# A change to a kernel

A Trainium2 kernel in raw Bass. Each change is traced through the code before it is run; then its result is given, and at the end why.

## The inputs

From the reference program:

~~~python
kernel_name = 'mk_prb_d2_jaxref_r8_5f08c1'
~~~

The reference program's inputs, by name, type and shape:

~~~text
L0_attn_x: float32 [1, 2048, 256]
L0_attn_Wqk: float32 [256, 256]
L0_attn_bqk: float32 [256]
L0_attn_Wv: float32 [256, 256]
L0_attn_bv: float32 [256]
L0_attn_Wu: float32 [256, 256]
L0_attn_bu: float32 [256]
L0_attn_Wo: float32 [256, 256]
L0_attn_bo: float32 [256]
L0_attn_ln_g: float32 [256]
L0_attn_ln_b: float32 [256]
L0_ffn_router_weight: float32 [8, 256]
L0_ffn_sh_gate: float32 [1024, 256]
L0_ffn_sh_up: float32 [1024, 256]
L0_ffn_sh_down: float32 [256, 1024]
L0_ffn_r_gate: float32 [128, 256]
L0_ffn_r_up: float32 [128, 256]
L0_ffn_r_down: float32 [256, 128]
L1_attn_W_q: float32 [256, 256]
L1_attn_W_dkv: float32 [64, 256]
L1_attn_W_uk: float32 [256, 64]
L1_attn_W_uv: float32 [256, 64]
L1_attn_W_o_w: float32 [256, 256]
L1_attn_W_o_b: float32 [256]
L1_ffn_gate_w: float32 [704, 256]
L1_ffn_up_w: float32 [704, 256]
L1_ffn_down_w: float32 [256, 704]
L1_ffn_gate_s: float32 [704]
L1_ffn_up_s: float32 [704]
L1_ffn_down_s: float32 [256]
~~~

## The kernel

This version passes the check below. Parts that the changes do not touch are left out, as marked.

~~~python
from contextlib import ExitStack
import concourse.bass as bass
from concourse import mybir
F32 = mybir.dt.float32
F32R = mybir.dt.float32r
BF16 = mybir.dt.bfloat16
ALU = mybir.AluOpType
ACT = mybir.ActivationFunctionType
AX_X = mybir.AxisListType.X
P = 128
T = 2048
D = 256
HEADS = 16
DH = D // HEADS
BLK = 512
NB = T // BLK
TPB = BLK // P
KD = D // P
INTER = 1024
MS = INTER // P
M0 = MS + 1
NR = 8
LAT = 64
M1 = 6
EPS = 1e-5
PAIRS = HEADS // 2
STACK = 3 * DH
QK_SCALE = 1.0 / DH ** 0.5
HI, LO = 0, 1
PASSES = ((HI, HI), (HI, LO), (LO, HI))
NEG = -1e30
RIGHT = "right"
LEADS, LAG = (8, 10, 12, 16), 3
STAGED = 16 * 6
NSTK = 4
RAW1 = KD * 512 + KD * 264 + KD * D + 2 * KD * M0 * P + M0 * D
RAW2 = KD * D + KD * 2 * LAT + 2 * D + 2 * KD * M1 * P + M1 * D + KD * D
def tally(plan, signals):
    count, table = {}, {}
    for step in plan:
        for name, n in signals[step[0]]:
            count[name] = count.get(name, 0) + n
            table[name, step] = count[name]
    return table
def stage1_plan():
    plan = [("ln", 0), ("w", 0), ("w", 1), ("T", 0, 0), ("T", 0, 1), ("wp", 2), ("proj", 0), ("w", 3), ("proj", 1),
            ("proj", 2), ("w", 4), ("proj", 3), ("w", 5), ("xb", 0)]
    for b in range(NB):
        for i in range(TPB):
            if b:
                plan.append(("proj", TPB * b + i))
            plan += [("ffn", b, 2 * i), ("ffn", b, 2 * i + 1)]
            if i == 1 and b + 1 < NB:
                plan += [("ln", b + 1), ("xb", b + 1)]
        if b + 1 < NB:
            plan += [("T", b + 1, 0), ("ffn", b, MS), ("comb", b), ("kv", b), ("T", b + 1, 1)]
            plan += [("down", TPB * b + i) for i in range(TPB)]
    b = NB - 1
    plan.remove(("ffn", b, 2 * TPB - 1))
    plan += [("kv", b), ("ffn", b, 2 * TPB - 1), ("kvx",), ("qT", 0, 0), ("ffn", b, MS), ("comb", b), ("qT", 0, 1)]
    plan += [("out", 0, 0), ("out", 0, 1)] + [("down", TPB * b + i) for i in range(3)]
    plan += [("oT", 0, 0), ("down", T // P - 1), ("oT", 0, 1), ("wo", 0, 0), ("wo", 0, 1), ("ln2", 0), ("into2",)]
    return plan
SIGNALS1 = {
    "into2": [("ones_set", 2), ("vv_set", 2)], "into3": [("slot_zero", 5)], "spare": [("slot_zero", 5)],
    "w": [("w_hi", 1), ("w_lo", 1)],
    "wp": [("w_hi", 1), ("wp_lo", 1)],
    "ln": [("stats", TPB), ("aggr", TPB), ("vareps", 1), ("rstd", 1), ("ln_done", TPB)],
    "xb": [("xb_done", 1)],
    "T": [("T_done", 1), ("T_hi", 1), ("T_lo", 1)],
    "proj": [("proj_done", 1), ("z_done", 2), ("top_done", 1), ("zrelu", 1), ("act_z", 2), ("q_done", 1), ("zt", 1), ("quv", 2)],
    "ffn": [("gu_done", 1), ("tanh_done", 1), ("w_done", 1), ("h_raw", 1), ("h_hi", 1), ("h_lo", 1)],
    "kv": [("kv_done", 1)],
    "comb": [("gap", 1), ("egap", 1), ("comb_step", 3)],
    "down": [("down_done", 1), ("routed", 1), ("res_done", 1)],
}
def stage2_plan():
    def chain(b):
        return {"qT": [("qT", b, 0)], "qT'": [("qT", b, 1)], "out": [("out", b, 0)], "out'": [("out", b, 1)],
                "oT": [("oT", b, 0)], "oT'": [("oT", b, 1)], "wo": [("wo", b, 0)],
                "wo'": [("wo", b, 1), ("ln2", b), ("xb2", b)], "xT": [("xT", b, 0)], "xT'": [("xT", b, 1)]}
    plan = [("xb2", 0), ("xT", 0, 0), ("w2", 0), ("xT", 0, 1), ("w2", 1), ("w2", 2), ("w2", 3), ("w2s",), ("w2p", 5), ("w2", 4)]
    for b in range(NB):
        nxt = chain(b + 1) if b + 1 < NB else dict.fromkeys(chain(0), [])
        plan += [("q", b, 0)] + nxt["qT"]
        if b == 0:
            plan += [("w2d",), ("w2", 6), ("w2p", 7)]
        plan += [("f1", b, 0), ("q", b, 1), ("st", b, 0)] + nxt["qT'"]
        plan += [("f1", b, 1), ("c", b)] + nxt["out"] + nxt["out'"]
        if b == NB - 1:
            plan += [("spare",), ("ld", 0, 0), ("ld", 0, 1)]
        plan += [("f1", b, 2), ("v", b, 0), ("f1", b, 3), ("k", b, 0)] + nxt["oT"] + [("f1", b, 4), ("k", b, 1)]
        plan += [("st", b, 1)] + nxt["oT'"] + [("f1", b, 5)] + nxt["wo"] + nxt["wo'"] + [("v", b, 1), ("d1", b, 0)]
        plan += nxt["xT"] + [("d1", b, 1)] + nxt["xT'"]
    return plan
# ... lines 96 to 117 left out
def stage3_plan():
    steps = [(j, p) for j in range(NB) for p in range(PAIRS)]
    maxima, ends, begins, turn = [], [], [], []
    for n, s in enumerate(steps):
        begins.append(len(maxima))
        if n < NSTK:
            maxima.append(("ld", *s))
        for n, unit in enumerate((i, c, e) for i in range(TPB) for c in range(s[0] + 1) for e in range(2)):
            maxima.append(("mx", *s, *unit))
            if n == 3:
                maxima += turn
        turn = [("mt", *s)]
        maxima.append(("mr", *s))
        ends.append(len(maxima) + 6)
    maxima += turn
    plan, done, products, extras = [], 0, [], []
    for n, s in enumerate(steps):
        count = TPB * (s[0] + 1)
        for kt in range(count):
            after = ends[n + 1] - ends[n] if n + 1 < len(steps) else 0
            goal = min(len(maxima), ends[n] + LEADS[s[0]] + kt * after // count)
            if n + NSTK < len(steps):
                goal = min(goal, begins[n + NSTK])
            goal = max(done, goal)
            half = max((done + goal) // 2, min(goal, ends[n]))
            plan += maxima[done:half]
            plan.append(("sxd" if kt >= TPB * s[0] else "sx", *s, kt))
            if kt == count - 1 and n + NSTK < len(steps):
                plan.append(("ld", *steps[n + NSTK]))
            plan += maxima[half:goal]
            done = goal
            products.append(("pv", *s, kt))
            if len(products) > LAG:
                step = products.pop(0)
                plan.append(step)
                if step[3] == TPB * (step[1] + 1) - 1:
                    plan.append(("cx", *step[1:3]))
                    extras.append(("ct", *step[1:3]))
                    if step[2] == PAIRS - 1:
                        extras += [(kind, step[1], i) for i in range(TPB) for kind in ("fa", "fb")]
                elif extras:
                    plan.append(extras.pop(0))
    plan += products + extras
    plan += [("cx", *steps[-1]), ("ct", *steps[-1])] + [(k, NB - 1, i) for i in range(TPB) for k in ("fa", "fb")]
    return plan
def whole_plan():
    plan2, plan3 = stage2_plan(), stage3_plan()
    loads = [s for s in plan3 if s[0] == "ld" and s[1] == 0 and s[2] < NSTK]
    first = ("sxd", 0, 0, 0)
    plan3 = [s for s in plan3 if s not in loads and s != first]
    cut = plan3.index(("mx", 0, 2, 0, 0, 0))
    head, plan3 = plan3[:cut], plan3[cut:]
    b = NB - 1
    take = lambda n: [head.pop(0) for _ in range(min(n, len(head)))]
    plan = []
    for s in plan2:
        if s == ("d1", b, 1):
            plan.append(first)
        plan.append(s)
        if s in (("f1", b, 3), ("k", b, 0), ("f1", b, 4), ("k", b, 1), ("f1", b, 5)):
            plan += take(4)
        if s == ("v", b, 1):
            plan += take(len(head))
    return stage1_plan() + plan + [("into3",)] + loads[2:] + plan3
SIGNALS3 = {
    "ld": [],
    "mx": [("mx_done", 1), ("mx_red", 1)],
    "mr": [("m_all", 1)],
    "mt": [("m_turned", 1), ("m_neg", 1)],
    "sx": [("s_done", 1), ("p_exp", 1)],
    "sxd": [("s_done", 1), ("p_exp", 1), ("p_masked", 1)],
    "pv": [("pv_done", 1)],
    "cx": [("cx_out", 1)],
    "ct": [("cx_turned", 1), ("cx_rden", 1), ("cx_norm", 2)],
    "fa": [("fin_turned", 1), ("fin_hi", 1), ("fin_lo", 1)],
    "fb": [("fin_done", 1), ("fin_sum", 1)],
}
def build(nc, A, out):
    plan3 = stage3_plan()
    plan = whole_plan()
    at = tally(plan, {**SIGNALS1, **SIGNALS2, **SIGNALS3})
    def before(step, kinds, n=1):
        where = plan.index(step) if step else len(plan)
        for s in reversed(plan[:where]):
            if s[0] in kinds:
                n -= 1
                if n == 0:
                    return s
        return None
    ctx = ExitStack()
    with ctx:
        def sb(name, shape, dt=F32, scope=ctx, side=None):
            return scope.enter_context(nc.sbuf_tensor(name, shape, dt, side=side))
        x = sb("x_res", [P, T // P, D])
        ident = sb("ident", [P, P])
# ... lines 213 to 251 left out
        s23 = ExitStack()
        vv = sb("vv", [P, T // P, HEADS, 32], F32, s23)
        wo1 = sb("wo1", [P, 2, KD, D], F32R, s23)
# ... lines 255 to 276 left out
        s2.close()
        s12.close()
        early = ExitStack()
        ks01 = sb("ks01", [P, 2, T], F32R, early, RIGHT)
        qs02 = sb("qs02", [P, 3, 2, BLK], F32R, early, RIGHT)
        cmask = sb("cmask", [P, BLK], F32, early, RIGHT)
        junk = sb("junk", [P, 2, BLK], BF16, early, RIGHT)
        mT = sb("mT", [2 * TPB, 2, P], F32R, early, RIGHT)
        mxp = sb("mxp", [P, 2, 2 * TPB, NB], F32, early, RIGHT)
        mall = sb("mall", [P, 2, 2 * TPB], F32, early, RIGHT)
        pr = sb("pr", [P, 4, 2, BLK], F32, early, RIGHT)
        ks23 = sb("ks23", [P, 2, T], F32R, s23)
        qs3 = sb("qs3", [P, 2, BLK], F32R, s23)
        ks = [ks01[:, 0, :], ks01[:, 1, :], ks23[:, 0, :], ks23[:, 1, :]]
        qs = [qs02[:, 0], qs02[:, 1], qs02[:, 2], qs3[:]]
        cxT = sb("cxT", [P, 2, 2 * P], F32, s23)
        rden = sb("rden", [P, 2, 2, 4], F32, s23)
        cx = sb("cx", [P, 2, TPB, D], F32, s23)
        fT = sb("fT", [P, 2, KD, P], F32R, s23)
        yo = sb("yo", [P, 2, D], F32, s23)
        s23.close()
        early.close()
        bank = [ctx.enter_context(nc.psum_tensor(f"bank{i}", [P, 512], F32)) for i in range(4)]
        pairA = ctx.enter_context(nc.psum_tensor("pairA", [P, 2, 512], F32))
        pairB = ctx.enter_context(nc.psum_tensor("pairB", [P, 2, 512], F32))
        gu = [pairA, pairB]
        scr_q = nc.dram_tensor("scr_q", [HEADS, STACK + 1, T], F32, kind="Internal").ap()
        scr_k = nc.dram_tensor("scr_k", [HEADS, STACK + 1, T], F32, kind="Internal").ap()
        names = {n for sig in (SIGNALS1, SIGNALS2, SIGNALS3) for v in sig.values() for n, _ in v}
        names |= {"x_first", "x_rest", "z_bias_in", "qv_in", "gate_up_in", "down_in", "const_in", "mhalf_set",
                  "small2_in", "large2_in", "vec2_in", "ones_set", "ones_stored", "vv_set", "cmask_in", "ident_in", "slot_zero"}
        names |= {f"staged{b}{which}" for b in range(NB) for which in range(2)}
        names |= {f"stack_in{i}" for i in range(NSTK)} | {f"{n}{i}" for n in ("m_row", "fin_stored") for i in range(2)}
        S = {n: ctx.enter_context(nc.semaphore(n)) for n in sorted(names)}
        def wait(eng, name, step):
            eng.wait_ge(S[name], at[name, step])
        def wait_stacks(eng, j, p):
            s = j * PAIRS + p
            eng.wait_ge(S[f"stack_in{s % NSTK}"], 64 * (s // NSTK + 1))
        def wait_row(eng, s):
            eng.wait_ge(S[f"m_row{s % 2}"], 32 * (s // 2 + 1))
        def last(kind):
            return before(None, (kind,))
        def stage1_over(eng):
            for name, kinds in (("down_done", "down"), ("kv_done", "kv"), ("res_done", "down"), ("h_hi", "ffn"),
                                ("h_lo", "ffn"), ("act_z", "proj"), ("quv", "proj"), ("q_done", "proj"), ("egap", "comb")):
                wait(eng, name, last(kinds))
        def stage2_over(eng):
            for name, kinds in (("nat_done", "d1"), ("nat_free", "d1"), ("col_lo", "k"), ("T2_hi", "xT"), ("T2_lo", "xT"),
                                ("h2_hi", "f1"), ("h2_lo", "f1"), ("o_gate", "out")):
                wait(eng, name, last(kinds))
            for which in range(2):
                eng.wait_ge(S[f"staged{NB - 1}{which}"], STAGED)
        def product(pe, out, lhsT, rhs, n, start=True, stop=True):
            steps = [(k, a, b) for k in range(n) for a, b in PASSES]
            for i, (k, a, b) in enumerate(steps):
                mm = pe.matmul(out, lhsT(a, k), rhs(b, k), start=start and i == 0, stop=stop and i == len(steps) - 1)
            return mm
        def tiles(i, w=P):
            return slice(i * w, (i + 1) * w)
        def landing(raw, shapes):
            at, views = 0, []
            for k, n in shapes:
                views.append(raw[:, at:at + k * n].rearrange("p (k n) -> p k n", k=k))
                at += k * n
            return views
        split1 = [wqv, wur, wg, wup, wdn, wo0]
        raw1v = landing(raw1, [(t.shape[2], t.shape[3]) for t in split1])
        scale1 = [1.0, 1.0, 1.0, 1.0, 0.5, 1.0]
        source1 = ["w_qv", "w_ur", "w_gate", "w_up", "w_down", "w_o"]
        arrived1 = [("qv_in", 32)] * 2 + [("gate_up_in", 32)] * 2 + [("down_in", 32)] * 2
        split2 = [wq1, wc1, wk1, wv1, wg1, wu1, wd1, wo1]
        raw2v = landing(raw2, [(KD, D), (KD, 2 * LAT), (1, D), (1, D), (KD, M1 * P), (KD, M1 * P), (M1, D), (KD, D)])
        arrived2 = [("small2_in", 64)] * 4 + [("large2_in", 64)] * 4
        source2 = ["w_q1", "w_c1", "w_k1", "w_v1", "w_gate1", "w_up1", "w_down1", "w_o1"]
        def halves2(i):
            if i in (2, 3):
                return raw2v[i][0:LAT, 0, :], split2[i][:, HI, :], split2[i][:, LO, :]
            return raw2v[i], split2[i][:, HI], split2[i][:, LO]
        bank_kv, bank_T, bank_n = bank[0], bank[1], bank[2:4]
        shared_free = {"T": "T_lo", "qT": "T2_lo", "oT": "T2_lo", "xT": "T2_lo",
                       "mt": "m_neg", "ct": "cx_norm", "fa": "fin_lo", "fb": "fin_sum"}
        nat_free = {"proj": "z_done", "down": "res_done", "out": "nat_free", "wo": "nat_free", "v": "nat_free",
                    "d1": "nat_free", "mx": "mx_red"}
        turn_of = {"down": "down_done", "mx": "mx_done"}
        def nat_bank(step):
            return None if step[0] == "proj" else (at[turn_of.get(step[0], "nat_done"), step] - 1) % 2
        nat_users = {}
        holder = [None, None]
        for s in plan:
            if s[0] in nat_free:
                mine = (0, 1) if nat_bank(s) is None else (nat_bank(s),)
                nat_users[s] = [h for i, h in enumerate(holder) if i in mine and h]
                for i in mine:
                    holder[i] = s
        def wait_nat(pe, step):
            for user in nat_users[step]:
                wait(pe, nat_free[user[0]], user)
        def wait_shared(pe, step):
            prev = before(step, tuple(shared_free))
            if prev:
                wait(pe, shared_free[prev[0]], prev)
        block = ctx.enter_context(nc.Block())
        @block.sync
        def _(sp):
# ... lines 382 to 408 left out
            for step in plan:
# ... lines 410 to 417 left out
                elif step[0] == "ld":
# ... lines 419 to 426 left out
                        sp.dma_start(cmask[:], A["causal"]).then_inc(S["cmask_in"], 16)
                    if s < NSTK:
                        sp.wait_ge(S["slot_zero"], (2, 4, 6, 10)[s])
                    else:
                        jj, pp = divmod(s - NSTK, PAIRS)
                        wait(sp, "s_done", ("sxd", jj, pp, TPB * (jj + 1) - 1))
                    for e in range(2):
                        sp.dma_start(ks[s % NSTK][64 * e:64 * e + STACK + 1, 0:(j + 1) * BLK].bitcast(F32),
                                     scr_k[2 * p + e, :, 0:(j + 1) * BLK]).then_inc(S[f"stack_in{s % NSTK}"], 16)
                        sp.dma_start(qs[s % NSTK][64 * e:64 * e + STACK + 1, e, :].bitcast(F32),
                                     scr_q[2 * p + e, :, tiles(j, BLK)]).then_inc(S[f"stack_in{s % NSTK}"], 16)
                elif step[0] == "mt":
                    _, j, p = step
                    s = j * PAIRS + p
                    wait(sp, "m_neg", step)
                    for e in range(2):
                        sp.dma_start(qs[s % NSTK][64 * e + STACK:64 * e + STACK + 1, e, :].bitcast(F32),
                                     mT[TPB * e:TPB * (e + 1), s % 2, :].bitcast(F32)).then_inc(S[f"m_row{s % 2}"], 16)
                elif step[0] == "fb":
                    _, j, i = step
                    wait(sp, "fin_sum", step)
                    sp.dma_start(out_v[:, TPB * j + i, :], yo[:, i % 2, :]).then_inc(S[f"fin_stored{i % 2}"], 16)
            for parity in range(2):
                sp.wait_ge(S[f"fin_stored{parity}"], 16 * (T // P // 2))
        @block.tensor
        def _(pe):
            def turn(psum, src, i):
                return pe.transpose(psum, src, ident[:])
            pe.wait_ge(S["ident_in"], 16)
            scores = 0
            for step in plan:
                kind = step[0]
                if kind == "into2":
                    stage1_over(pe)
                elif kind == "into3":
                    stage2_over(pe)
                    wait(pe, "w2p_lo", ("w2p", 7))
# ... lines 464 to 470 left out
                elif kind == "proj":
# ... lines 472 to 478 left out
                    product(pe, bank_n[0][:], lhs, lambda a, k: wqv[:, a, k, :], KD)
                    product(pe, bank_n[1][:, 0:264], lhs, lambda a, k: wur[:, a, k, :], KD).then_inc(S["proj_done"], 1)
                elif kind == "ffn":
                    _, b, m = step
# ... lines 483 to 486 left out
                    if f >= 2:
                        wait(pe, "h_raw", ("ffn", *divmod(f - 2, M0)))
                    rhs = lambda a, k: xT1[:, a, k, :]
                    product(pe, gu[f % 2][:, 0, :], lambda a, k: wg[:, a, k, tiles(m)], rhs, KD)
                    product(pe, gu[f % 2][:, 1, :], lambda a, k: wup[:, a, k, tiles(m)], rhs, KD).then_inc(S["gu_done"], 1)
                elif kind == "kv":
                    b = step[1]
                    for i in range(TPB):
                        n = TPB * b + i
                        wait(pe, "quv", ("proj", n))
                        wait(pe, "q_done", ("proj", n))
                        for hf in range(2):
                            mm = pe.matmul(bank_kv[:, tiles(hf)], qn[:, n, tiles(hf)], vn[:, b % 2, i, tiles(hf)],
                                           start=(n == 0 and hf == 0), stop=(n == T // P - 1), skip_group_check=True)
                    mm.then_inc(S["kv_done"], 1)
                elif kind == "down":
                    n = step[1]
                    b, i = divmod(n, TPB)
                    wait(pe, "h_lo", ("ffn", b, MS))
                    wait_nat(pe, step)
                    if n == 0:
# ... lines 508 to 510 left out
                    product(pe, o[:, D:], lambda a, m: hT1[:, a, MS, tiles(i)], lambda a, m: wdn[:, a, MS, :], 1)\
                        .then_inc(S["down_done"], 1)
                elif kind in ("qT", "oT", "xT"):
                    _, b, k = step
# ... lines 515 to 520 left out
                        src = qn[:, TPB * b + i, tiles(k)] if kind == "qT" else on[:, i, tiles(k)]
                        mm = turn(bank_T[:, tiles(i)], src, i)
                    mm.then_inc(S["T2_done"], 1)
                elif kind in ("out", "wo", "v", "d1"):
# ... lines 525 to 527 left out
                    if kind == "out":
                        wait(pe, "kv_lo", ("kvx",))
                        wait(pe, "T2_lo", ("qT", b, 1))
                    if kind == "wo":
                        wait(pe, "T2_lo", ("oT", b, 1))
# ... lines 533 to 555 left out
                elif kind in ("q", "c", "k"):
                    b = step[1]
                    prev = before(step, ("q", "c", "k"))
                    if prev:
                        wait(pe, "col_lo", prev)
                    else:
                        wait(pe, "kv_raw", ("kvx",))
                    rhs = lambda a, k: xT2[:, a, k, :]
                    if kind == "q":
# ... lines 565 to 588 left out
                elif kind == "mx":
# ... lines 590 to 594 left out
                    pe.matmul(bank_n[nat_bank(step)][:, 0:w], qs[slot][:, e, tiles(i)], ks[slot][:, c * BLK:c * BLK + w],
                              start=True, stop=True).then_inc(S["mx_done"], 1)
                elif kind == "mt":
                    _, j, p = step
# ... lines 599 to 616 left out
                elif kind == "pv":
# ... lines 618 to 620 left out
                    off = max(0, kt - TPB * j) * P
                    wait(pe, "p_masked" if own[0] == "sxd" else "p_exp", own)
                    if kt == 0 and (j or p):
                        wait(pe, "cx_out", before(step, ("cx",)))
                    elif kt == 0:
                        wait(pe, "col_lo", last("k"))
                        wait(pe, "nat_free", last("v"))
                    todo = [(e, hf) for hf in range(2) for e in range(2) if off < (hf + 1) * 2 * P]
                    for e, hf in todo:
                        lo = max(off, hf * 2 * P)
                        c = 2 * e + hf
                        mm = pe.matmul(bank[0][32 * c:32 * c + 32, lo - hf * 2 * P:2 * P], vv[:, kt, 2 * p + e, :],
                                       pr[:, g % 4, e, lo:(hf + 1) * 2 * P], start=(kt == 0),
                                       stop=(kt == TPB * j + 2 * hf + 1))
                    mm.then_inc(S["pv_done"], 1)
                elif kind == "ct":
                    _, j, p = step
                    wait(pe, "cx_out", ("cx", j, p))
                    wait_shared(pe, step)
                    for t in range(2):
                        mm = pe.transpose(bank[1][:, tiles(t)], cxT[:, p % 2, tiles(t)], ident[:])
                    mm.then_inc(S["cx_turned"], 1)
                elif kind == "fa":
                    _, j, i = step
                    wait(pe, "cx_norm", ("ct", j, PAIRS - 1))
                    wait_shared(pe, step)
                    for k in range(KD):
                        mm = pe.transpose(bank[1][:, tiles(k)], cx[:, j % 2, i, tiles(k)], ident[:])
                    mm.then_inc(S["fin_turned"], 1)
                elif kind == "fb":
                    _, j, i = step
                    wait(pe, "fin_lo", ("fa", j, i))
                    wait_shared(pe, step)
                    product(pe, bank[1][:, 0:D], lambda a, k: fT[:, a, k, :], lambda a, k: wo1[:, a, k, :], KD)\
                        .then_inc(S["fin_done"], 1)
        @block.scalar
        def _(act):
            for step in plan:
                kind = step[0]
                if kind == "into2":
                    stage1_over(act)
                elif kind == "into3":
                    stage2_over(act)
                elif kind in ("w", "wp"):
                    i = step[1]
                    act.wait_ge(S[arrived1[i][0]], arrived1[i][1])
                    act.activation(split1[i][:, HI], raw1v[i], ACT.Copy, scale=scale1[i]).then_inc(S["w_hi"], 1)
                elif kind == "T":
                    _, b, k = step
                    wait(act, "T_done", step)
                    if b:
                        wait(act, "gu_done", ("ffn", b - 1, MS))
                    act.activation(xT1[:, HI, k, :], bank_T[:], ACT.Copy).then_inc(S["T_hi"], 1)
                elif kind == "proj":
                    n = step[1]
                    wait(act, "z_done", step)
                    if n >= 2:
                        wait(act, "quv", ("proj", n - 2))
                        wait(act, "q_done", ("proj", n - 2))
                    act.activation(ez[:, n % 2, :], z[:, n % 2, 0:D], ACT.Exp).then_inc(S["act_z"], 1)
                    act.activation(tz[:, n % 2, :], z[:, n % 2, D:3 * D], ACT.Tanh, scale=0.5).then_inc(S["act_z"], 1)
                elif kind == "ffn":
# ... lines 683 to 685 left out
                    if f >= 2:
                        wait(act, "h_raw", ("ffn", *divmod(f - 2, M0)))
                    act.activation(tg1[:, f % 2, :], gu[f % 2][:, 0, :], ACT.Tanh, scale=0.5).then_inc(S["tanh_done"], 1)
                    wait(act, "h_raw", step)
# ... lines 690 to 692 left out
                    if b:
                        wait(act, "down_done", ("down", TPB * b - 1))
                    act.activation(hT1[:, HI, m, :], hr1[:, f % 2, :], ACT.Copy).then_inc(S["h_hi"], 1)
                elif kind == "comb":
                    b = step[1]
                    wait(act, "gap", step)
                    act.activation(gate[:, 1, tiles(b, TPB)], gate[:, 0, tiles(b, TPB)], ACT.Exp).then_inc(S["egap"], 1)
                elif kind in ("w2", "w2p"):
                    raw, hi, lo = halves2(step[1])
                    act.wait_ge(S[arrived2[step[1]][0]], arrived2[step[1]][1])
                    if step[1] == 6:
                        wait(act, "down_scaled", ("w2d",))
                    act.activation(hi, raw, ACT.Copy).then_inc(S["w2_hi"], 1)
                elif kind == "kvx":
                    wait(act, "kv_raw", step)
                    act.activation(kvb[:, HI], kvr[:], ACT.Copy).then_inc(S["kv_hi"], 1)
                elif kind in ("qT", "oT", "xT"):
                    _, b, k = step
                    wait(act, "T2_done", step)
                    if kind == "qT" and b == 0:
                        wait(act, "proj_done", last("proj"))
                    to = xT2 if kind == "xT" else qT2
                    act.activation(to[:, HI, k, :], bank_T[:], ACT.Copy).then_inc(S["T2_hi"], 1)
                elif kind in ("q", "k"):
                    _, b, hf = step
                    wait(act, "col_done", step)
                    prev = before(step, ("st",))
                    if prev:
                        act.wait_ge(S["staged{}{}".format(*prev[1:])], STAGED)
                    elif hf == 0:
                        wait(act, "w2_lo", ("w2", 4))
                    act.activation(qks[:, HI, hf, :], bank[0][:], ACT.Copy).then_inc(S["col_hi"], 1)
                elif kind == "c":
                    wait(act, "col_done", step)
                    act.activation(cT[0:LAT, HI, :], bank[0][0:LAT, :], ACT.Copy).then_inc(S["col_hi"], 1)
                elif kind == "f1":
                    _, b, m = step
# ... lines 730 to 741 left out
                    if b:
                        wait(act, "nat_done", ("d1", b - 1, 1))
                    act.activation(hT2[:, HI, m, :], hr2[:, f % 2, :], ACT.Copy).then_inc(S["h2_hi"], 1)
                elif kind == "mt":
                    _, j, p = step
                    s = j * PAIRS + p
                    if s == 0:
                        wait(act, "nat_free", last("out"))
                    wait(act, "m_turned", step)
                    if s >= 2:
# ... lines 752 to 754 left out
                elif kind in ("sx", "sxd"):
# ... lines 756 to 758 left out
                    wait(act, "s_done", step)
                    if g == 0:
                        wait(act, "nat_free", last("wo"))
                        wait(act, "nat_done", last("wo"))
                    if g >= 4:
                        act.wait_ge(S["pv_done"], g - 3)
                    act.activation(pr[:, g % 4, :, off:], gu[g % 2][:, :, off:], ACT.Exp, scale=QK_SCALE)\
                        .then_inc(S["p_exp"], 1)
                elif kind == "cx":
                    _, j, p = step
                    wait(act, "pv_done", ("pv", j, p, TPB * (j + 1) - 1))
                    s = j * PAIRS + p
                    if s >= 2:
                        wait(act, "cx_turned", ("ct", *divmod(s - 2, PAIRS)))
                    act.activation(cxT[:, p % 2, :], bank[0][:, 0:2 * P], ACT.Copy).then_inc(S["cx_out"], 1)
                elif kind == "fa":
                    _, j, i = step
                    wait(act, "fin_turned", step)
                    prev = before(step, ("fb",))
                    if prev:
                        wait(act, "fin_done", prev)
                    act.activation(fT[:, HI], bank[1][:, 0:D].rearrange("p (k t) -> p k t", k=KD), ACT.Copy)\
                        .then_inc(S["fin_hi"], 1)
        @block.vector
        def _(dve):
            def normalise(which, source, to, count, sems, waits):
                stats, aggr, eps, rs, done = sems
                for i in range(count):
                    dve.bn_stats(stat[:, which, i, :], source(i)).then_inc(S[stats], 1)
                dve.wait_ge(S[stats], waits[stats])
                for i in range(count):
                    dve.bn_aggr(mvar[:, which, i, :], stat[:, which, i, :]).then_inc(S[aggr], 1)
                dve.wait_ge(S[aggr], waits[aggr])
                dve.tensor_scalar(veps[:, which, 0:count], mvar[:, which, 0:count, 1], EPS, None, ALU.add)\
                    .then_inc(S[eps], 1)
                dve.wait_ge(S[rs], waits[rs])
                for i in range(count):
                    dve.tensor_scalar(to(i), source(i), mvar[:, which, i, 0:1], rstd[:, which, i:i + 1],
                                      ALU.subtract, ALU.mult).then_inc(S[done[i]], 1)
            def normalise_gain(source, to, gain, bias, count, sems, waits):
# ... lines 799 to 804 left out
                dve.wait_ge(S[aggr], waits[aggr])
                dve.tensor_scalar(veps[:, 1, 0:count], mvar[:, 1, 0:count, 1], EPS, None, ALU.add).then_inc(S[eps], 1)
                for i in range(count):
                    dve.scalar_tensor_tensor(to(i), source(i), mvar[:, 1, i, 0:1], gain, ALU.subtract, ALU.mult)\
# ... lines 809 to 812 left out
                for i in range(count):
                    dve.scalar_tensor_tensor(to(i), to(i), rstd[:, 1, i:i + 1], bias, ALU.mult, ALU.add)\
                        .then_inc(S[done], 1)
            def low(out, raw, hi, sem, scale=1.0):
                if scale == 1.0:
                    dve.tensor_tensor(out, raw, hi, ALU.subtract).then_inc(S[sem], 1)
                else:
                    dve.scalar_tensor_tensor(out, raw, scale, hi, ALU.mult, ALU.subtract).then_inc(S[sem], 1)
            for step in plan:
# ... lines 822 to 845 left out
                elif kind == "proj":
# ... lines 847 to 850 left out
                    if n >= 2:
                        wait(dve, "quv", ("proj", n - 2))
                        wait(dve, "q_done", ("proj", n - 2))
                    dve.tensor_tensor(z[:, n % 2, 0:512], bank_n[0][:], bias_z[:, 0:512], ALU.add).then_inc(S["z_done"], 1)
                    dve.tensor_tensor(z[:, n % 2, 512:776], bank_n[1][:, 0:264], bias_z[:, 512:776], ALU.add)\
                        .then_inc(S["z_done"], 1)
# ... lines 857 to 864 left out
                elif kind == "ffn":
# ... lines 866 to 868 left out
                    dve.scalar_tensor_tensor(tg1[:, f % 2, :], tg1[:, f % 2, :], 1.0, gu[f % 2][:, 0, :],
                                             ALU.add, ALU.mult).then_inc(S["w_done"], 1)
                    if f >= 2:
                        wait(dve, "h_lo", ("ffn", *divmod(f - 2, M0)))
                    wait(dve, "w_done", step)
                    dve.tensor_tensor(hr1[:, f % 2, :], gu[f % 2][:, 1, :], tg1[:, f % 2, :], ALU.mult)\
                        .then_inc(S["h_raw"], 1)
                elif kind == "comb":
                    b = step[1]
                    sl = tiles(b, TPB)
                    wait(dve, "top_done", ("proj", TPB * b + TPB - 1))
                    dve.tensor_tensor(gate[:, 0, sl], top[:, sl, 1], top[:, sl, 0], ALU.subtract).then_inc(S["gap"], 1)
                    wait(dve, "egap", step)
                    c0 = at["comb_step", step] - 3
                    dve.tensor_scalar(gate[:, 2, sl], gate[:, 1, sl], 1.0, None, ALU.add).then_inc(S["comb_step"], 1)
                    dve.wait_ge(S["comb_step"], c0 + 1)
                    dve.reciprocal(gate[:, 2, sl], gate[:, 2, sl]).then_inc(S["comb_step"], 1)
# ... lines 886 to 931 left out
                elif kind == "out":
# ... lines 933 to 936 left out
                    if prev:
                        wait(dve, "nat_free", prev)
                    wait(dve, *(("T2_done", ("xT", b - 1, 1)) if b else ("T_done", last("T"))))
                    wait(dve, "ln_halved", ("kvx",))
                    normalise_gain(lambda t: o[:, tiles(t, D)], lambda t: on[:, 2 * pair + t, :], lng[:], lnb[:], 2,
                                   ("o_stats", "o_aggr", "o_eps", "o_rstd", ["o_centred", "nat_free"], "o_norm"),
                                   {n: at[n, step] for n in ("o_stats", "o_aggr", "o_rstd", "o_centred", "nat_free")})
                elif kind == "wo" or kind == "d1":
# ... lines 945 to 947 left out
                    wait(dve, "nat_done", step)
                    wait(dve, *(("xb2_done", ("xb2", b)) if kind == "d1" else ("res_done", ("down", TPB * b + TPB - 1))))
                    dve.tensor_tensor(x[:, n:n + 2, :], o[:].rearrange("p (t d) -> p t d", t=2), x[:, n:n + 2, :], ALU.add)\
                        .then_inc(S["nat_free"], 1)
                elif kind == "ln2":
                    b = step[1]
                    wait(dve, "nat_free", ("wo", b, 1))
                    wait(dve, "T2_done", ("oT", b, 1))
                    if b:
# ... lines 957 to 967 left out
                elif kind == "v":
# ... lines 969 to 973 left out
                    dve.tensor_copy(vv[:, n:n + 2, :, 0:DH], o[:].rearrange("p (t h d) -> p t h d", t=2, h=HEADS))\
                        .then_inc(S["nat_free"], 1)
                elif kind == "f1":
                    _, b, m = step
                    f = b * M1 + m
                    wait(dve, "tanh2_done", step)
                    dve.scalar_tensor_tensor(tg2[:, f % 2, :], tg2[:, f % 2, :], 1.0, gu[f % 2][:, 0, :],
                                             ALU.add, ALU.mult).then_inc(S["w2_done"], 1)
                    if f >= 2:
                        wait(dve, "h2_lo", ("f1", *divmod(f - 2, M1)))
# ... lines 984 to 986 left out
                elif kind == "mx":
# ... lines 988 to 990 left out
                    if units == 0:
                        dve.wait_ge(S["cmask_in"], 16)
                        wait(dve, "o_gate", last("out"))
                    wait(dve, "mx_done", step)
                    to = mxp[:, (j * PAIRS + p) % 2, TPB * e + i, c:c + 1]
                    if c < j:
                        dve.tensor_reduce(to, scores[:], AX_X, ALU.max).then_inc(S["mx_red"], 1)
                    else:
                        w = (i + 1) * P
                        if units >= 2:
                            dve.wait_ge(S["mx_red"], units - 1)
                        dve.tensor_tensor_reduce(junk[:, units % 2, 0:w], scores[:, 0:w], cmask[:, BLK - w:], 1.0, 0.0,
                                                 ALU.add, ALU.max, to).then_inc(S["mx_red"], 1)
                elif kind == "mr":
                    _, j, p = step
                    s = j * PAIRS + p
                    wait(dve, "mx_red", ("mx", j, p, TPB - 1, j, 1))
                    if s >= 2:
                        wait(dve, "m_turned", ("mt", *divmod(s - 2, PAIRS)))
                    dve.tensor_reduce(mall[:, s % 2, :], mxp[:, s % 2, :, 0:j + 1], AX_X, ALU.max).then_inc(S["m_all"], 1)
                elif kind == "ct":
                    _, j, p = step
                    wait(dve, "cx_turned", step)
                    turned = bank[1][:, 0:2 * P].rearrange("p (t e h w) -> p t e h w", t=2, e=2, h=2)
                    den = bank[1][:, 0:2 * P].rearrange("p (t c w) -> p t c w", t=2, c=4)[:, :, :, DH]
                    prev = before(step, ("ct",))
                    if prev:
                        wait(dve, "cx_norm", prev)
                    if j >= 2:
                        wait(dve, "fin_turned", ("fa", j - 2, TPB - 1))
                    dve.reciprocal(rden[:, p % 2, :, :], den).then_inc(S["cx_rden"], 1)
                    wait(dve, "cx_rden", step)
                    for t in range(2):
                        to = cx[:, j % 2].rearrange("p (h t) (g d) -> p t g h d", t=2, d=DH)[:, t, 2 * p:2 * p + 2]
                        scale = rden[:, p % 2, t, :].rearrange("p (e h) -> p e h", e=2).unsqueeze(3)\
                            .broadcast_to([P, 2, 2, DH])
                        dve.tensor_tensor(to, turned[:, t, :, :, 0:DH], scale, ALU.mult).then_inc(S["cx_norm"], 1)
                elif kind == "fa":
                    wait(dve, "fin_hi", step)
                    low(fT[:, LO], bank[1][:, 0:D].rearrange("p (k t) -> p k t", k=KD), fT[:, HI], "fin_lo")
                elif kind == "fb":
                    _, j, i = step
                    n = TPB * j + i
                    wait(dve, "fin_done", step)
                    if n >= 2:
                        dve.wait_ge(S[f"fin_stored{i % 2}"], 16 * (n // 2))
                    dve.tensor_tensor(yo[:, i % 2, :], bank[1][:, 0:D], x[:, n, :], ALU.add).then_inc(S["fin_sum"], 1)
        @block.gpsimd
        def _(pool):
            pool.memset(mhalf[:], -0.5).then_inc(S["mhalf_set"], 1)
            pool.wait_ge(S["mhalf_set"], 1)
            def power(which, count, sem_in, value, sem_out):
                pool.wait_ge(S[sem_in], value)
                pool.tensor_tensor(rstd[:, which, 0:count], veps[:, which, 0:count], mhalf[:, 0:count], ALU.pow)\
                    .then_inc(S[sem_out], 1)
            for step in plan:
                kind = step[0]
                if kind == "into2":
                    stage1_over(pool)
                    pool.memset(ones_row[:, 0], 0.0).then_inc(S["ones_set"], 1)
                    pool.memset(ones_row[:, 1], 1.0).then_inc(S["ones_set"], 1)
                    pool.memset(vv[:, :, :, DH + 1:], 0.0).then_inc(S["vv_set"], 1)
                    pool.memset(vv[:, :, :, DH], 1.0).then_inc(S["vv_set"], 1)
                elif kind == "spare":
                    wait(pool, "T2_done", ("qT", NB - 1, 1))
                    wait(pool, "o_gate", last("out"))
                    for slot in range(2):
# ... lines 1058 to 1082 left out
                elif kind == "proj":
                    n = step[1]
                    b, i = divmod(n, TPB)
                    if b >= 2:
                        wait(pool, "kv_done", ("kv", b - 2))
                    wait(pool, "act_z", step)
                    pool.tensor_tensor(tz[:, n % 2, :], tz[:, n % 2, :], z[:, n % 2, D:3 * D], ALU.mult)\
# ... lines 1090 to 1105 left out
                elif kind == "out":
                    _, b, pair = step
                    prev = before(step, ("out",))
                    if prev:
                        wait(pool, "nat_free", prev)
                    power(1, 2, "o_eps", at["o_eps", step], "o_rstd")
                    if pair == 0:
                        wait(pool, "quv", ("proj", TPB * b + TPB - 1))
                    wait(pool, "o_norm", step)
                    sl = slice(2 * pair, 2 * pair + 2)
# ... lines 1116 to 1143 left out
def kernel(**inputs):
# ... lines 1145 to 1148 left out
    def padded(w, axis):
        pad = [(0, 0)] * w.ndim
        pad[axis] = (0, M1 * P - w.shape[axis])
        return np.pad(w, pad)
# ... lines 1153 to 1185 left out
    for name, value in laid.items():
        value = np.ascontiguousarray(value)
        arrays[f"in_{name}"] = value
        aps[name] = nc.dram_tensor(f"in_{name}", value.shape, mybir.dt.from_np(value.dtype), kind="ExternalInput").ap()
    out = nc.dram_tensor("out_y", (T, D), F32, kind="ExternalOutput").ap()
# ... lines 1191 to 1194 left out
~~~

## The check

Each version is built for the chip and then run in the instruction-level simulator with its race detector on. The run must end, and the outputs must be finite and agree with the reference within bounds. A version can fail by a data race, a semaphore race, a deadlock, NaN or inf, wrong values, a read of memory that it has not written, or a refusal by the build. The simulator fills memory that was never written with NaN and refuses most reads of bytes that still belong to an earlier tile. The race detector takes semaphore waits and drains, with what follows from them, as order. Queue order serves between TensorE's matmuls and transposes, except in the row-tile case below; on another engine it does not order a compute instruction's write after an earlier compute instruction's read, whatever the distance. It also counts as data races, when nothing orders them, two engines on one PSUM bank and 32-partition quadrant, reads included; two matmuls from different row tiles of one tiling mode into one bank and quadrant; and two Pool instructions in which different Q7 cores both read or both write the same 16 partitions, the cores being counted from each operand's start partition. A wait on an engine's compute instruction covers its earlier compute instructions. Most reads of SBUF or PSUM bytes last written under another tensor's name are refused, padding included.

## Change 1, to the kernel above

~~~diff
--- before.py
+++ after.py
@@ -47,17 +47,18 @@
             ("proj", 2), ("w", 4), ("proj", 3), ("w", 5), ("xb", 0)]
     for b in range(NB):
         for i in range(TPB):
-            if b:
+            if b and i:
                 plan.append(("proj", TPB * b + i))
             plan += [("ffn", b, 2 * i), ("ffn", b, 2 * i + 1)]
             if i == 1 and b + 1 < NB:
                 plan += [("ln", b + 1), ("xb", b + 1)]
         if b + 1 < NB:
             plan += [("T", b + 1, 0), ("ffn", b, MS), ("comb", b), ("kv", b), ("T", b + 1, 1)]
+            plan += [("proj", TPB * (b + 1))]
             plan += [("down", TPB * b + i) for i in range(TPB)]
     b = NB - 1
     plan.remove(("ffn", b, 2 * TPB - 1))
-    plan += [("kv", b), ("ffn", b, 2 * TPB - 1), ("kvx",), ("qT", 0, 0), ("ffn", b, MS), ("comb", b), ("qT", 0, 1)]
+    plan += [("kv", b), ("qT", 0, 0), ("ffn", b, 2 * TPB - 1), ("kvx",), ("qT", 0, 1), ("ffn", b, MS), ("comb", b)]
     plan += [("out", 0, 0), ("out", 0, 1)] + [("down", TPB * b + i) for i in range(3)]
     plan += [("oT", 0, 0), ("down", T // P - 1), ("oT", 0, 1), ("wo", 0, 0), ("wo", 0, 1), ("ln2", 0), ("into2",)]
     return plan
@@ -158,13 +159,15 @@
                 elif extras:
                     plan.append(extras.pop(0))
     plan += products + extras
-    plan += [("cx", *steps[-1]), ("ct", *steps[-1])] + [(k, NB - 1, i) for i in range(TPB) for k in ("fa", "fb")]
+    plan += [("cx", *steps[-1]), ("ct", *steps[-1]), ("fa", NB - 1, 0)]
+    for i in range(TPB):
+        plan += [("fa", NB - 1, i + 1)] * (i + 1 < TPB) + [("fz", NB - 1, i)]
     return plan
 def whole_plan():
     plan2, plan3 = stage2_plan(), stage3_plan()
     loads = [s for s in plan3 if s[0] == "ld" and s[1] == 0 and s[2] < NSTK]
-    first = ("sxd", 0, 0, 0)
-    plan3 = [s for s in plan3 if s not in loads and s != first]
+    first = [("sxd", 0, 0, kt) for kt in range(TPB)]
+    plan3 = [s for s in plan3 if s not in loads + first]
     cut = plan3.index(("mx", 0, 2, 0, 0, 0))
     head, plan3 = plan3[:cut], plan3[cut:]
     b = NB - 1
@@ -172,13 +175,13 @@
     plan = []
     for s in plan2:
         if s == ("d1", b, 1):
-            plan.append(first)
+            plan.append(first[0])
         plan.append(s)
         if s in (("f1", b, 3), ("k", b, 0), ("f1", b, 4), ("k", b, 1), ("f1", b, 5)):
             plan += take(4)
         if s == ("v", b, 1):
             plan += take(len(head))
-    return stage1_plan() + plan + [("into3",)] + loads[2:] + plan3
+    return stage1_plan() + plan + [("into3",)] + loads[2:] + first[1:] + plan3
 SIGNALS3 = {
     "ld": [],
     "mx": [("mx_done", 1), ("mx_red", 1)],
@@ -191,6 +194,7 @@
     "ct": [("cx_turned", 1), ("cx_rden", 1), ("cx_norm", 2)],
     "fa": [("fin_turned", 1), ("fin_hi", 1), ("fin_lo", 1)],
     "fb": [("fin_done", 1), ("fin_sum", 1)],
+    "fz": [("fin_done", 1), ("fin_sum", 1)],
 }
 def build(nc, A, out):
     plan3 = stage3_plan()
@@ -292,7 +296,7 @@
         cxT = sb("cxT", [P, 2, 2 * P], F32, s23)
         rden = sb("rden", [P, 2, 2, 4], F32, s23)
         cx = sb("cx", [P, 2, TPB, D], F32, s23)
-        fT = sb("fT", [P, 2, KD, P], F32R, s23)
+        fT = sb("fT", [P, 2, 2, KD, P], F32R, s23)
         yo = sb("yo", [P, 2, D], F32, s23)
         s23.close()
         early.close()
@@ -357,8 +361,8 @@
         shared_free = {"T": "T_lo", "qT": "T2_lo", "oT": "T2_lo", "xT": "T2_lo",
                        "mt": "m_neg", "ct": "cx_norm", "fa": "fin_lo", "fb": "fin_sum"}
         nat_free = {"proj": "z_done", "down": "res_done", "out": "nat_free", "wo": "nat_free", "v": "nat_free",
-                    "d1": "nat_free", "mx": "mx_red"}
-        turn_of = {"down": "down_done", "mx": "mx_done"}
+                    "d1": "nat_free", "mx": "mx_red", "fz": "fin_sum"}
+        turn_of = {"down": "down_done", "mx": "mx_done", "fz": "fin_done"}
         def nat_bank(step):
             return None if step[0] == "proj" else (at[turn_of.get(step[0], "nat_done"), step] - 1) % 2
         nat_users = {}
@@ -442,7 +446,7 @@
                     for e in range(2):
                         sp.dma_start(qs[s % NSTK][64 * e + STACK:64 * e + STACK + 1, e, :].bitcast(F32),
                                      mT[TPB * e:TPB * (e + 1), s % 2, :].bitcast(F32)).then_inc(S[f"m_row{s % 2}"], 16)
-                elif step[0] == "fb":
+                elif step[0] in ("fb", "fz"):
                     _, j, i = step
                     wait(sp, "fin_sum", step)
                     sp.dma_start(out_v[:, TPB * j + i, :], yo[:, i % 2, :]).then_inc(S[f"fin_stored{i % 2}"], 16)
@@ -647,11 +651,15 @@
                     for k in range(KD):
                         mm = pe.transpose(bank[1][:, tiles(k)], cx[:, j % 2, i, tiles(k)], ident[:])
                     mm.then_inc(S["fin_turned"], 1)
-                elif kind == "fb":
+                elif kind in ("fb", "fz"):
                     _, j, i = step
                     wait(pe, "fin_lo", ("fa", j, i))
-                    wait_shared(pe, step)
-                    product(pe, bank[1][:, 0:D], lambda a, k: fT[:, a, k, :], lambda a, k: wo1[:, a, k, :], KD)\
+                    if kind == "fb":
+                        wait_shared(pe, step)
+                    else:
+                        wait_nat(pe, step)
+                    o = bank[1] if kind == "fb" else bank_n[nat_bank(step)]
+                    product(pe, o[:, 0:D], lambda a, k: fT[:, i % 2, a, k, :], lambda a, k: wo1[:, a, k, :], KD)\
                         .then_inc(S["fin_done"], 1)
         @block.scalar
         def _(act):
@@ -774,10 +782,10 @@
                 elif kind == "fa":
                     _, j, i = step
                     wait(act, "fin_turned", step)
-                    prev = before(step, ("fb",))
+                    prev = before(step, ("fb", "fz")) if i < 2 else ("fb" if j < NB - 1 else "fz", j, i - 2)
                     if prev:
                         wait(act, "fin_done", prev)
-                    act.activation(fT[:, HI], bank[1][:, 0:D].rearrange("p (k t) -> p k t", k=KD), ACT.Copy)\
+                    act.activation(fT[:, i % 2, HI], bank[1][:, 0:D].rearrange("p (k t) -> p k t", k=KD), ACT.Copy)\
                         .then_inc(S["fin_hi"], 1)
         @block.vector
         def _(dve):
@@ -1026,15 +1034,17 @@
                             .broadcast_to([P, 2, 2, DH])
                         dve.tensor_tensor(to, turned[:, t, :, :, 0:DH], scale, ALU.mult).then_inc(S["cx_norm"], 1)
                 elif kind == "fa":
+                    i = step[2]
                     wait(dve, "fin_hi", step)
-                    low(fT[:, LO], bank[1][:, 0:D].rearrange("p (k t) -> p k t", k=KD), fT[:, HI], "fin_lo")
-                elif kind == "fb":
+                    low(fT[:, i % 2, LO], bank[1][:, 0:D].rearrange("p (k t) -> p k t", k=KD), fT[:, i % 2, HI], "fin_lo")
+                elif kind in ("fb", "fz"):
                     _, j, i = step
                     n = TPB * j + i
                     wait(dve, "fin_done", step)
                     if n >= 2:
                         dve.wait_ge(S[f"fin_stored{i % 2}"], 16 * (n // 2))
-                    dve.tensor_tensor(yo[:, i % 2, :], bank[1][:, 0:D], x[:, n, :], ALU.add).then_inc(S["fin_sum"], 1)
+                    o = bank[1] if kind == "fb" else bank_n[nat_bank(step)]
+                    dve.tensor_tensor(yo[:, i % 2, :], o[:, 0:D], x[:, n, :], ALU.add).then_inc(S["fin_sum"], 1)
         @block.gpsimd
         def _(pool):
             pool.memset(mhalf[:], -0.5).then_inc(S["mhalf_set"], 1)
~~~

### Trace

1. Hunks in order.
   - stage1_plan, loop: `proj 4(b+1)` moves from the head of block b+1 to just after `T(b+1,1)`, ahead of block b's downs. It touches bank_n, z, tz, ez, vn and xT1.
   - stage1_plan, end: `qT(0,0)` moves ahead of `ffn(3,7)` and `kvx`; `qT(0,1)` moves ahead of `ffn(3,MS)` and `comb`. These touch bank_T and qT2.
   - stage3_plan tail: `fb(3,i)` becomes `fz(3,i)`, issued one `fa` late.
   - whole_plan: `sxd(0,0,1..3)` moves to just after `into3` and the loads.
   - SIGNALS3: `fz` increments fin_done and fin_sum.
   - fT gains a slot dimension.
   - nat_free and turn_of gain `fz`, so it uses bank_n.
   - sync, tensor, scalar and vector: `fz` branches, and fT indexed by `i % 2`.

2. Early proj, bank_n. For b=0 the order is T(1,0), ffn(0,8), comb, kv, T(1,1), proj 4, down 0..3, then ffn(1,0), ffn(1,1), proj 5. nat_users comes from the plan: proj 4 finds holder proj 3 in both banks, waiting z_done at its second increment. down 0 and down 1 find proj 4. proj 5 finds down 2 and down 3 and waits res_done. The trips b=1 and b=2 repeat this. At b=3 the loop appends only proj 13, 14 and 15, and proj 12 came from the b=2 trip. Each proj occurs once and in ascending order, so the `n - 2` waits keep their meaning.

3. Early proj, operands. Does xT1 hold block b+1? T(b+1,1) stands before proj in every queue. The wait on T_lo is in left-out lines of the proj branch. proj 0 likewise directly needs such a wait, as only `wp` lies between it and T(0,1), but whether the wait is unconditional is not visible. For overwriting, T(b+2) waits `gu_done` of ffn(b+1,MS), which PE issues after the last proj of that block. vn uses slot `b % 2`: proj 8 writes slot 0, and Pool waits `kv_done` of kv(0) under `if b >= 2`. proj 4 writes slot 1, unused before.

4. Could early proj close a cycle? PE proj 4 needs z_done of proj 3. DVE adds z after proj_done, with quv and q_done of proj 2 long issued. ACT needs z_done, and Pool needs act_z. None of these visible waits names a down of block b. The downs then need z_done of proj 4. No cycle appears.

5. Stage 1 end. The plan is now kv(3), qT(0,0), ffn(3,7), kvx, qT(0,1), ffn(3,8), comb(3). Could qT2 lie over bytes still in use? ACT waits `proj_done` of the last proj, and its `T2_done` wait covers PE's earlier kv(3), which itself waited quv and q_done of proj 15. DVE's low part presumably follows T2_hi (line left out). The only instructions qT(0,0) newly overtakes are those of ffn(3,7) and kvx. ffn(3,8) uses the same weights and xT1 and already followed qT(0,0) in the old plan. qT(0,1) newly overtakes ffn(3,8) and comb, and old qT(0,0) had overtaken both. kvx touches kvr and kvb, which qT does not read. Where these tensors lie is left out.

6. bank_T there: qT(0,0) has T(3,1) as previous shared user and waits T_lo if its left-out branch calls wait_shared; qT(0,1) would wait T2_lo of qT(0,0). PE does ffn(3,7) between. DVE reaches qT(0,0)'s low part without needing ffn(3,7), so nothing circles. `out` still waits kv_lo of kvx and T2_lo of qT(0,1), both earlier in the plan. comb(3) still precedes the last downs.

7. Stage 3 head. maxima has ld(0,0) at 0, eight mx, mr at 9, ld(0,1) at 10, mt(0,0) at 15, mr(0,1) at 20, ld(0,2) at 21 and mx(0,2,0,0,0) at 22. At kt=0, goal is 16+8=24 and half is 16, so `cut` falls in maxima[16:24], before sxd(0,0,1). Thus head holds mt(0,0), and no moved step was in it. The row written by mt(0,0) is issued before stage 3's moved steps.

8. Moved sxd 1..3: g=1,2,3 as before, since order among sx steps is unchanged. pr slots are 1,2,3, and none has an earlier user in stage 3. ACT's `if g >= 4` first applies at g=4: pv_done ≥ 1, whose pv(0,0,0) is issued once four products exist. Did that change? plan3 still has its pv steps in place; pv(0,0,0) precedes sxd(0,1,0) except through LAG: products reach four at kt=3 of step 0, so pv(0,0,0) follows the old sxd(0,0,3) slot and precedes g=4. Good. g=5 needs pv_done ≥ 2, which is issued after g=4.

9. Do pr slots 1..3 lie over live stage 2 bytes? ACT ran `stage2_over(act)` at into3, before them. ld(1,0) waits s_done of sxd(0,0,3), now earlier. PE's gu reuse waits are left out, but the g sequence they count is the same.

10. fT slots. fa(0,0): no predecessor. fa(0,1) waits fb(0,0), more than needed. fa(0,2) waits fin_done of fb(0,0), slot 0's last reader. fa(1,0) waits fb(0,3), which covers fb(0,2) because PE matmuls complete in order. The tail is fa30, fa31, fz30, fa32, fz31, fa33, fz32, fz33. fa31's `before` gives fb(2,3), slot 1's last reader. fa32 waits fz30 and fa33 waits fz31, both already issued on PE. DVE's LO write follows fin_hi, thus the same wait.

11. Tail banks. fin_done is 12 after the fbs, so fz gets 13..16 and banks 0,1,0,1. fz30 and fz31 wait mx_red of the last mx in each bank; fz32 waits fin_sum of fz30. The Trainium skill's PSUM page makes ScalarE or VectorE meeting TensorE in one bank and quadrant an error; DVE reads bank_n while PE's fa writes bank[1], a separate bank. bank[1]: fa31's previous shared user is fa30, with fin_lo, DVE's last read; fa30 waits cx_norm. fz reads fT after fin_lo of its own fa.

12. yo and stores: fz30 has n=12 and waits fin_stored0 ≥ 96, six even stores. n=15 waits fin_stored1 ≥ 112, seven odd stores. SP issues fz stores, and the final waits of 128 are met. fin_sum values are tallied by plan.

13. Space and shapes: fT grows from 2048 to 4096 bytes per partition. Stage 3's printed tensors total about 141 KB with x and ident, against roughly 208 KiB usable; the other ctx tensors are left out. `fT[:, i % 2, HI]` is [P, KD, P], matching the rearranged bank. Only yo shifts, and it is written after fin_done, well past stage 2. `[...] * False` gives an empty list, so fa(3,4) never exists.

14. Weighing: no fault is found in the printed lines. The riskiest new access is fz writing bank_n beside the DVE traffic, closed by `wait_nat(pe, step)`; next is fa31 overwriting fT slot 1, closed by the fin_done wait on fb(2,3). The remainder of the risk lies in left-out waits for the early proj and the early qT. The forecast is a pass.

Verdict before the run: it passes the check (chance of passing: 83 in 100).

### Result

The version passed the check.

## Why change 1 passed

A near version read memory that it had not written, or went out of bounds:

~~~text
RuntimeError: Attempt to read data for sbuf tensor fT (id: 76) accessed memory that's potentially conflicting with
  - wu1 (line 214, 
~~~

From that version to this one:

~~~diff
--- before.py
+++ after.py
@@ -1035,4 +1035,5 @@
                         dve.tensor_tensor(to, turned[:, t, :, :, 0:DH], scale, ALU.mult).then_inc(S["cx_norm"], 1)
                 elif kind == "fa":
+                    i = step[2]
                     wait(dve, "fin_hi", step)
                     low(fT[:, i % 2, LO], bank[1][:, 0:D].rearrange("p (k t) -> p k t", k=KD), fT[:, i % 2, HI], "fin_lo")
~~~

The easiest place to break was the Vector engine's `fa` branch. `fT` now has two slots chosen by `i % 2`, but the old branch never unpacked its step. The line `i = step[2]` makes `fT[:, i % 2, HI]` and `fT[:, i % 2, LO]` the slot that ScalarE fills for the same step; ScalarE and TensorE unpack `_, j, i = step` themselves.

The near version lacks that single line. Python then keeps the `i` of an earlier step in the same function, likely an `mx` step, whose branch uses `TPB * e + i`. With an odd leftover at the first `fa`, the subtraction reads slot 1 of `fT` while only slot 0 has been written. Those bytes last belonged to `wu1`, which is what the message reports for a read of `fT`. The message does not name the step or the value of `i`. Before the change there was one slot and no index, so the missing unpack did no harm.

The deciding rule comes from the check's text and the message: most reads of bytes last written under another name are refused, this one among them. Slot reuse is held by `("fb" if j < NB - 1 else "fz", j, i - 2)` for `i >= 2`, and by `before(step, ("fb", "fz"))` for the first two tiles.

On a chip. No chip run of this version is shown, and a pass in the simulator leaves that open.

The trace in hindsight. The forecast of a pass was right. Steps 10 to 12 decided it: slot reuse of `fT`, fin_done 13..16 on banks 0,1,0,1, and store waits 96, 112 and 128 all recount correctly, as do the cut position in step 7 and the 141 KB in step 13. Step 9 names the wrong load: with `PAIRS` = 8 the load that waits `s_done` of sxd(0,0,3) is ld(0,4), while ld(1,0) waits that of sxd(0,4,3); the wait is still met, so the forecast does not change. There is a gap: no step asks where the Vector engine's `fa` branch gets `i`, which is where the near version failed; step 10 takes its LO write as matched with `fin_hi` and stops. Steps 3, 5 and 6 rested on left-out waits and tensor places for the early proj and qT; the pass settles those doubts for the simulator only.

To carry over. When a buffer gains a slot index in branches of several engine functions, check that each branch binds the index from its own step, because a leftover Python loop variable selects the wrong slot without a build error.
